# A change to a kernel

A Trainium2 kernel in raw Bass. Each change is traced through the code before it is run; then its result is given, and at the end why.

## The inputs

From the reference program:

~~~python
kernel_name = 'mk_gnn_ffn_d1_gnn_r8_7d8d88'
~~~

The reference program's inputs, by name, type and shape:

~~~text
x: float32 [1250, 512]
src: int32 [40000]
dst: int32 [40000]
L0_gnn_W1: float32 [512, 16]
L0_gnn_b1: float32 [16]
L0_gnn_W2: float32 [16, 512]
L0_gnn_b2: float32 [512]
L0_ffn_Wr: float32 [512, 8]
L0_ffn_br: float32 [8]
L0_ffn_W1: float32 [8, 512, 256]
L0_ffn_b1: float32 [8, 256]
L0_ffn_W2: float32 [8, 256, 512]
L0_ffn_b2: float32 [8, 512]
~~~

## The kernel

This version passes the check below. Parts that the changes do not touch are left out, as marked.

~~~python
import concourse.bass as bass
from concourse import mybir
from contextlib import ExitStack, nullcontext
F32 = mybir.dt.float32
BF16 = mybir.dt.bfloat16
I16 = mybir.dt.int16
I32 = mybir.dt.int32
ALU = mybir.AluOpType
ACT = mybir.ActivationFunctionType
X = mybir.AxisListType.X
N = 1250
D = 512
P = 128
NT = 10
TAIL = N - (NT - 1) * P
NC, KE = 320, 125
NB, GB = NC // 2, 4
NG, GC = NB // GB, 2 * GB
WD = 12
MC = NT * WD
WIDTH = [8] * (NG // 2) + [10] * (NG // 4) + [WD] * (NG // 4)
SPANS = [8] * (NC // 16) + [4] * (NC // 8)
NS = len(SPANS)
SW = 40
CW = NT * P + SW
RING = 4
XB = 20
LAG = 2
PR = 5
SROWS = 80
WS = 40
NWS, MS = NT * P // WS, NT * WS
NE, HID = 8, 256
SLOTS = (N - NE) // P + NE
ROW = D + 4
NOBODY = 1 << 20
EPS = 1e-5
GH = 16
G48 = 3 * GH
WC = GH + 8
def program(nc, x, edges, order, ends, gW1, gb1, gW2, gb2, Wr, br, fW1, fb1, fW2, fb2, out):
    ctx = ExitStack()
    with ctx:
        def sb(name, shape, dt):
            return ctx.enter_context(nc.sbuf_tensor(name, shape, dt))
        def sem(name):
            return ctx.enter_context(nc.semaphore(name))
        routed = nc.dram_tensor("routed", [SLOTS * P, ROW], F32, kind="Internal").ap()
        xt = sb("xt", [P, NT, ROW], F32)
        w1 = sb("w1", [P, NE, 4, HID], F32)
        w2 = sb("w2", [P, NE, 2, D], F32)
        b1t = sb("b1t", [P, 2, NE], F32)
        b2f = sb("b2f", [P, NE, D], F32)
        ct = [sb("ct0", [P, NT, CW], BF16), sb("ct1", [P, NT, NT * P], BF16)]
        oh = sb("oh", [KE, RING, GB, P, 2], BF16)
        mvr = sb("mv", [P, 4800], BF16)
        mv = mvr[0:KE, 0:RING * GB * MC * 2].rearrange("p (n k) -> p n k", n=RING)
        ir2 = sb("ir2", [KE, P, 2], I16)
        im2 = {w: sb(f"im{w}", [KE, NT * w, 2], I16) for w in (8, 10, WD)}
        R16 = sb("R16", [KE, NC], I16)
        Q16 = sb("Q16", [KE, NC], I16)
        G16 = sb("G16", [KE, NC], I16)
        badI = sb("badI", [1, 2], I32)
        vio = sb("vio", [P, NT], F32)
        odd = sb("odd", [P, 3], F32)
        onesf = sb("onesf", [P, P], F32)
        identf = sb("identf", [P, P], F32)
        identb = sb("identb", [P, P], BF16)
        upper = sb("upper", [P, P], BF16)
        onesb = sb("onesb", [P, P], BF16)
        zerob = sb("zerob", [P, P], BF16)
        zeros = zerob[:, 0:1].to_broadcast([P, NT * SW])
        s48 = sb("s48", [G48, GH], F32)
        w0 = sb("w0", [P, 4, WC], F32)
        wc = sb("wc", [P, 4, WC], F32)
# ... lines 76 to 104 left out
        def cut(region, n, cursor):
            a = region[:, cursor[0]:cursor[0] + n]
            cursor[0] += n
            return a
# ... lines 109 to 123 left out
        unord = cut(c1, 500, at)[0:SROWS, :]
        inrow = cut(c1, 501, at)[0:SROWS, :]
        top = cut(c1, 4, at)
        at = [0]
        xs12 = cut(c1, 12 * ROW, at).rearrange("p (j c) -> p j c", j=12)
        c0 = ct[0][:, :, :].rearrange("p q d -> p (q d)").bitcast(F32)
        at = [0]
        hp = cut(c0, 2 * HID, at).rearrange("p (a h) -> p a h", a=2)
        hT = cut(c0, 2 * HID, at).rearrange("p (a h) -> p a h", a=2)
        yb = cut(c0, 4 * D, at).rearrange("p (a d) -> p a d", a=4)
        tw = xs5[0:KE, 0, 0:MS].bitcast(I16).rearrange("p (k two) -> p k two", two=2)
        K16 = xs5[0:KE, 1, 0:NC // 2].bitcast(I16)
        mvs = mvr[0:KE, 0:4 * MS * 2].rearrange("p (n a k c) -> p n a k c", a=2, k=MS, c=2)
        def xs(j):
            return xs12[:, j, :] if j < 12 else xs5[:, j - 12, :]
        PS = [ctx.enter_context(nc.psum_tensor(f"ps{i}", [P, 512], F32)) for i in range(8)]
        pH = PS[6][:, 0:NT * WC].rearrange("p (q f) -> p q f", q=NT)
        pCs = PS[6][:, 0:WC]
        pWz = PS[6][0:G48, 0:NE]
        pBz = PS[6][:, NE:2 * NE]
        pX = [PS[0], PS[1], PS[3], PS[7]]
        pZ = PS[7][:, 0:NT * GH].rearrange("p (q f) -> p q f", q=NT)
        pOut = PS[7][:, 0:NT]
        pBad = PS[5][0:1, 0:1]
        pDeg = PS[3][:, 0:NT]
        pA = [PS[4], PS[5], PS[2]]
        def span(s):
            return PS[s % PR][:, 0:NT * SW].rearrange("p (q i) -> p q i", q=NT)
        ABLK = [(0, 512), (512, 1024), (1024, 1280)]
        pLg = PS[6][:, 0:NT * NE].rearrange("p (q e) -> p q e", q=NT)
        pRk = PS[7][:, 0:NT * NE].rearrange("p (q e) -> p q e", q=NT)
        pCn = PS[3][:, 0:NE]
        s_edge = sem("s_edge")
        s_end = sem("s_end")
        s_x = [sem(f"s_xl{i}") for i in range(4)]
        s_gw = sem("s_gw")
        s_w1 = sem("s_w1")
        s_w2 = sem("s_w2")
        s_it = sem("s_it")
        s_init = sem("s_init")
        s_pad = sem("s_pad")
        s_cst = sem("s_cst")
        s_s48 = sem("s_s48")
        s_pl = sem("s_pl")
        s_dv = sem("s_dv")
        s_key = sem("s_key")
        s_pl2 = sem("s_pl2")
        s_zc = sem("s_zc")
        s_base = sem("s_base")
        s_hq = sem("s_hq")
        s_bn = sem("s_bn")
        s_ba = sem("s_ba")
        s_nw = sem("s_nw")
        s_cs = sem("s_cs")
        s_w2t = sem("s_w2t")
        s_wc = sem("s_wc")
        s_wz = sem("s_wz")
        s_xr = sem("s_xr")
        s_ve = sem("s_ve")
        s_sq = sem("s_sq")
        s_xp = sem("s_xp")
        s_xe = sem("s_xe")
        s_h = sem("s_h")
        s_xb = sem("s_xb")
        s_gen = sem("s_gen")
        s_free = sem("s_free")
        s_blk = sem("s_blk")
        s_ev = sem("s_ev")
        s_car = sem("s_car")
        s_vio = sem("s_vio")
        s_bad = sem("s_bad")
        s_flag = sem("s_flag")
        s_sgen = sem("s_sgen")
        s_sfree = sem("s_sfree")
        s_swin = sem("s_swin")
        s_sc = sem("s_sc")
        s_sk = sem("s_sk")
        s_sdeg = sem("s_sdeg")
        s_sve = sem("s_sve")
        s_ssq = sem("s_ssq")
        s_deg = sem("s_deg")
        s_h3 = sem("s_h3")
        s_ag = sem("s_ag")
        s_age = sem("s_age")
        s_z = sem("s_z")
        s_o = sem("s_o")
        s_x1 = sem("s_x1")
        s_st = sem("s_st")
        s_lg = sem("s_lg")
        s_oho = sem("s_oho")
        s_rk = sem("s_rk")
        s_pos = sem("s_pos")
        s_te = sem("s_te")
        s_scat = sem("s_scat")
        s_xs = [sem(f"s_xs{j}") for j in range(SLOTS)]
        s_f0 = sem("s_f0")
        s_ft = sem("s_ft")
# ... lines 221 to 229 left out
        def chain(eng, s):
            n = [0]
            def link(ins):
                n[0] += 1
                ins.then_inc(s, 1)
                eng.wait_ge(s, n[0])
            return link
        def bad(eng, name):
            r = eng.alloc_register(name)
            eng.wait_ge(s_flag, 1)
            eng.load([r], badI[0:1, 0:1])
            return r
        def chosen(eng, name):
            regs = [eng.alloc_register(f"{name}_e{j}") for j in range(SLOTS + 1)]
            eng.wait_ge(s_te, 1)
            eng.load(regs, tei[0:1, 0:SLOTS + 1])
            return [eng.snap(r, min_val=0, max_val=NE - 1) for r in regs[:SLOTS]], regs[SLOTS]
        def holds(eng, empty, j):
            return nullcontext() if j < NT else eng.If_lt(empty, SLOTS - j)
        def places(eng, regs, table, i, most):
            eng.load(regs, table[0:1, i:i + len(regs)])
            return [eng.snap(r, min_val=0, max_val=most) for r in regs]
        @block.sync
        def _(eng):
            eng.dma_start(eI.rearrange("p a c two -> p (a c two)").bitcast(I32), edges.rearrange("p a c -> p (a c)")).then_inc(s_edge, 16)
            eng.dma_start(bnd, ends[0:1, :].broadcast_to([P, NC])).then_inc(s_edge, 16)
            eng.dma_start(lastI, ends[1:2, :]).then_inc(s_end, 16)
            eng.dma_start(dI, order).then_inc(s_end, 16)
            eng.dma_start(w0[:, :, 0:GH], gW1.rearrange("(k p) f -> p k f", p=P)).then_inc(s_gw, 16)
            eng.dma_start(b2g[:, :], gb2.rearrange("(a d) -> a d", a=1).broadcast_to([P, D])).then_inc(s_gw, 16)
            eng.dma_start(b1g[:, :], gb1.rearrange("(a d) -> a d", a=1).broadcast_to([P, GH])).then_inc(s_gw, 16)
            for i in range(3):
                eng.dma_start(w2g[i * GH:(i + 1) * GH, :], gW2).then_inc(s_gw, 16)
            eng.dma_start(w0[:, :, GH:WC], Wr.rearrange("(k p) e -> p k e", p=P)).then_inc(s_gw, 16)
            eng.dma_start(w2g[G48:G48 + 1, :], gb2.rearrange("(a d) -> a d", a=1)).then_inc(s_gw, 16)
            eng.dma_start(brb[:, :], br.rearrange("(a e) -> a e", a=1).broadcast_to([P, NE])).then_inc(s_gw, 16)
            for i in range(4):
                eng.wait_ge(s_x[i], 16)
            for e in range(NE):
                eng.dma_start(w1[:, e, :, :], fW1[e].rearrange("(k p) h -> p k h", p=P)).then_inc(s_w1, 16)
            for e in range(NE):
                eng.dma_start(w2[:, e, :, :], fW2[e].rearrange("(k p) o -> p k o", p=P)).then_inc(s_w2, 16)
            eng.dma_start(b1t[:, :, :], fb1).then_inc(s_w2, 16)
            eng.dma_start(b2f[:, :, :], fb2.rearrange("(a e) o -> a e o", a=1).broadcast_to([P, NE, D])).then_inc(s_w2, 16)
            eng.wait_ge(s_it, 1)
            for j in range(SLOTS):
                eng.dma_start(routed[j * P:(j + 1) * P, :], initr[:, :]).then_inc(s_init, 16)
            eng.wait_ge(s_scat, 16 * NT)
            empty = chosen(eng, "sp")[1]
            for j in range(SLOTS):
                with holds(eng, empty, j):
                    eng.dma_start(xs(j), routed[j * P:(j + 1) * P, :]).then_inc(s_xs[j], 16)
            for j in range(SLOTS):
                with holds(eng, empty, j):
                    eng.wait_ge(s_out[j % 4], 16 * (j // 4 + 1))
        @block.gpsimd
        def _(eng):
            eng.memset(identf[:, :], 0.0).then_inc(s_pl, 1)
            eng.memset(onesf[:, :], 1.0).then_inc(s_pl, 1)
            eng.iota(ir2[:, :, :], [[1, P], [0, 2]], base=0, channel_multiplier=0).then_inc(s_cst, 1)
            for w in im2:
                eng.iota(im2[w][:, :, :], [[WD, NT], [1, w], [0, 2]], base=0, channel_multiplier=0).then_inc(s_cst, 1)
            eng.wait_ge(s_pl, 2)
            eng.affine_select(out=identf[:, :], in_=identf[:, :], compare_op=ALU.not_equal, fill=1.0,
                              base=0, pattern=[[-1, P]], channel_multiplier=1).then_inc(s_cst, 1)
            for g in (0, NG // 2, 3 * NG // 4):
                eng.memset(lim[:, GC * g:NC], SW - WIDTH[g]).then_inc(s_pl2, 1)
                eng.wait_ge(s_pl2, g // (NG // 4) - (g > 0) + 1)
            eng.memset(odd[:, :], 0.0).then_inc(s_pl2, 1)
            eng.wait_ge(s_edge, 32)
            eng.tensor_copy(firsts, bnd[0:1, :]).then_inc(s_pl2, 1)
            eng.wait_ge(s_pl2, 5)
            for a, z, n in ((0, NC // 2, 8), (NC // 2, NC, 4)):
                m = (z - a) // n
                f = firsts[:, a:z].rearrange("p (s c) -> p s c", c=n)
                eng.tensor_tensor(off[:, a:z].rearrange("p (s c) -> p s c", c=n), f,
                                  f[:, :, 0:1].to_broadcast([1, m, n]), ALU.subtract).then_inc(s_pl2, 1)
                eng.tensor_copy(baseI[:, SPANS.index(n):SPANS.index(n) + m], f[:, :, 0]).then_inc(s_pl2, 1)
            eng.wait_ge(s_pl2, 9)
            for g in (0, NG // 2, 3 * NG // 4):
                c = slice(GC * g, GC * (g + WIDTH.count(WIDTH[g])))
                last = eng.tensor_scalar(offI[:, c], off[:, c], 0.0, float(SW - WIDTH[g]), ALU.max, ALU.min)
                last.then_inc(s_base, 1)
            eng.memset(ct[0][:, 6:NT, :].rearrange("p q d -> p (q d)").bitcast(F32), 0.0).then_inc(s_zc, 1)
            eng.memset(initr[:, 0:D + 2], 0.0).then_inc(s_pl, 1)
            eng.memset(initr[:, D + 2:ROW].bitcast(I32), NOBODY).then_inc(s_it, 1)
            eng.memset(xt[:, :, D + 3:ROW], 0.0).then_inc(s_pl, 1)
            eng.memset(identb[:, :], 0.0).then_inc(s_pl, 1)
            eng.memset(onesb[:, :], 1.0).then_inc(s_pl, 1)
            eng.memset(zerob[:, :], 0.0).then_inc(s_pl, 1)
            eng.memset(s48[:, :], 0.0).then_inc(s_pl, 1)
            eng.memset(upper[:, :], 1.0).then_inc(s_pl, 1)
            eng.memset(valid[:, :], 1.0).then_inc(s_pl, 1)
            eng.wait_ge(s_pl, 10)
            eng.affine_select(out=identb[:, :], in_=identb[:, :], compare_op=ALU.not_equal, fill=1.0,
                              base=0, pattern=[[-1, P]], channel_multiplier=1).then_inc(s_cst, 1)
            eng.affine_select(out=upper[:, :], in_=upper[:, :], compare_op=ALU.is_gt, fill=0.0,
                              base=0, pattern=[[1, P]], channel_multiplier=-1).then_inc(s_cst, 1)
            eng.iota(iotae[:, :, :], [[0, NT], [1, NE]], base=0, channel_multiplier=0,
                     allow_small_or_imprecise_dtypes=True).then_inc(s_cst, 1)
            eng.iota(k128[:, :, :], [[0, NE], [P, NT]], base=0, channel_multiplier=0,
                     allow_small_or_imprecise_dtypes=True).then_inc(s_cst, 1)
            eng.iota(iotaj[:, :, :], [[1, SLOTS], [0, NE]], base=0, channel_multiplier=0,
                     allow_small_or_imprecise_dtypes=True).then_inc(s_cst, 1)
            eng.iota(xt[:, :, D + 2].bitcast(I32), [[P, NT]], base=0, channel_multiplier=1).then_inc(s_cst, 1)
            for i in range(3):
                eng.affine_select(out=s48[:, :], in_=s48[:, :], compare_op=ALU.not_equal, fill=1.0,
                                  base=-GH * i, pattern=[[-1, GH]], channel_multiplier=1).then_inc(s_s48, 1)
                eng.wait_ge(s_s48, i + 1)
            eng.affine_select(out=valid[:, :], in_=valid[:, :], compare_op=ALU.is_gt, fill=0.0,
                              base=N, pattern=[[-P, NT]], channel_multiplier=-1).then_inc(s_cst, 1)
            eng.wait_ge(s_end, 32)
            eng.wait_ge(s_base, 3)
            eng.tensor_copy(lasts, lastI).then_inc(s_pl2, 1)
            eng.tensor_tensor(off, off, lim, ALU.subtract).then_inc(s_pl2, 1)
            eng.tensor_copy(inrow, dI).then_inc(s_pl2, 1)
            eng.wait_ge(s_pl2, 12)
            eng.tensor_tensor(unord, inrow[:, 0:500], inrow[:, 1:501], ALU.subtract).then_inc(s_pl2, 1)
            eng.tensor_tensor(spn, lasts, firsts, ALU.subtract).then_inc(s_pl2, 1)
            eng.tensor_scalar(off, off, 0.0, None, ALU.max).then_inc(s_pl2, 1)
            eng.wait_ge(s_pl2, 13)
            eng.tensor_scalar(unord, unord, 0.0, None, ALU.max).then_inc(s_pl2, 1)
            eng.wait_ge(s_pl2, 16)
            eng.tensor_tensor(spn, spn, lim, ALU.add).then_inc(s_pl2, 1)
            eng.wait_ge(s_pl2, 17)
            eng.tensor_scalar(spn, spn, 1.0 - SW, 0.0, ALU.add, ALU.max).then_inc(s_pl2, 1)
            eng.wait_ge(s_pl2, 18)
            eng.tensor_tensor(spn, spn, off, ALU.add).then_inc(s_pl2, 1)
            eng.wait_ge(s_gw, 16 * 9)
            for q in range(NT):
                eng.wait_ge(s_bn, q + 1)
                eng.wait_ge(s_xp, q + 1)
                eng.tensor_tensor(xt[:, q, 0:D], xt[:, q, 0:D], b2g[:, :], ALU.add).then_inc(s_xb, 1)
            eng.wait_ge(s_init, 16 * SLOTS)
            eng.wait_ge(s_st, 1)
            eng.wait_ge(s_pos, 1)
            for q in range(NT):
                r = N - q * P if q == NT - 1 else P
                eng.indirect_dma_start(
                    out=routed, out_offset=bass.IndirectOffsetOnAxis(ap=posi[0:r, q:q + 1], axis=0),
                    in_=xt[0:r, q, :], in_offset=None).then_inc(s_scat, 16)
            empty = chosen(eng, "pool")[1]
            for j in range(SLOTS):
                with holds(eng, empty, j):
                    eng.wait_ge(s_f2, j + 1)
                    eng.indirect_dma_start(
                        out=out, out_offset=bass.IndirectOffsetOnAxis(ap=xs(j)[:, D + 2:D + 3].bitcast(I32), axis=0),
                        in_=yb[:, j % 4, :], in_offset=None, bounds_check=N - 1, oob_is_err=False).then_inc(s_out[j % 4], 16)
        @block.scalar
        def _(eng):
            eng.wait_ge(s_edge, 32)
            for i in range(3):
                eng.dma_start(xt[:, 3 * i:3 * i + 3, 0:D],
                              x[3 * i * P:(3 * i + 3) * P, :].rearrange("(q p) d -> p q d", p=P)).then_inc(s_x[i], 16)
            eng.wait_ge(s_pad, 1)
            eng.dma_start(xt[0:N - 9 * P, 9, 0:D], x[9 * P:N, :]).then_inc(s_x[3], 16)
            def transposed(n):
                eng.wait_ge(s_xp, n + 1)
                if n >= 2:
                    eng.wait_ge(s_h, n - 1)
                eng.activation(xnT[:, n % 2, :], PS[5][:, :], ACT.Copy).then_inc(s_xe, 1)
            eng.wait_ge(s_cs, 2)
            eng.activation(w2t[:, :, :], PS[5][:, 0:4 * (G48 + 1)].rearrange("p (k f) -> p k f", k=4), ACT.Copy).then_inc(s_w2t, 1)
            regs = [eng.alloc_register(f"act_b{i}") for i in range(15)]
            eng.wait_ge(s_zc, 2)
            eng.wait_ge(s_base, 3)
            for s in range(NS):
                if s % 15 == 0:
                    base = places(eng, regs, baseI, s, N - 1)
                if s == 36:
                    eng.wait_ge(s_ve, 1)
                    eng.activation(sm[:, 1, :], sm[:, 0, :], ACT.Sqrt).then_inc(s_sq, 1)
                for n in range(NT):
                    if sum(SPANS[:s]) <= 2 * (XB + 8 * n + 5) < sum(SPANS[:s + 1]):
                        transposed(n)
                eng.wait_ge(s_blk, s + 1)
                eng.wait_ge(s_ev, s)
                eng.activation(ct[0][:, :, bass.ds(base[s % 15] + 1, SW - 1)], span(s)[:, :, 1:SW], ACT.Copy).then_inc(s_ev, 1)
            eng.wait_ge(s_ve, 2)
            eng.activation(sm[:, 1, :], sm[:, 0, :], ACT.Sqrt).then_inc(s_sq, 1)
            with eng.If_ne(bad(eng, "act_bad"), 0):
                eng.wait_ge(s_sve, 1)
                eng.activation(sm[:, 1, :], sm[:, 0, :], ACT.Sqrt).then_inc(s_ssq, 1)
            for layer in range(2):
                for i, (a, b) in enumerate(ABLK):
                    eng.wait_ge(s_ag, 3 * layer + i + 1)
                    eng.activation(aggT[0:G48, a:b], pA[i][0:G48, 0:b - a], ACT.Copy).then_inc(s_age, 1)
            eng.wait_ge(s_ve, 3)
            eng.activation(sm[:, 1, :], sm[:, 0, :], ACT.Sqrt).then_inc(s_sq, 1)
            def routed_t(j):
                eng.wait_ge(s_ft, j + 1)
                if j >= 2:
                    eng.wait_ge(s_fh, j - 1)
                eng.activation(xnT[:, j % 2, :], PS[j % 2][:, :], ACT.Copy).then_inc(s_fx, 1)
            def relu(j):
                eng.wait_ge(s_fp, j + 1)
                if j >= 2:
                    eng.wait_ge(s_fy, j - 1)
                for m in range(2):
                    last = eng.activation(hT[:, j % 2, m * P:(m + 1) * P], PS[4 + j % 2][:, m * P:(m + 1) * P],
                                          ACT.Relu, bias=b1t[:, m, ex[j]])
                last.then_inc(s_fr, 1)
            eng.wait_ge(s_w2, 16 * (NE + 2))
            ex, empty = chosen(eng, "act")
            ex = [bass.ds(e, 1) for e in ex]
            routed_t(0)
            for j in range(SLOTS + 1):
                if j >= 1:
                    with holds(eng, empty, j - 1):
                        relu(j - 1)
                if j + 1 < SLOTS:
                    with holds(eng, empty, j + 1):
                        routed_t(j + 1)
        @block.tensor
        def _(eng):
            between = {}
            def weights(k):
                if k == 0:
                    eng.wait_ge(s_gw, 16 * 9)
                last = eng.matmul(pCs, onesf[:, :], w0[:, k, :], start=k == 0, stop=k == 3)
                if k == 3:
                    last.then_inc(s_cs, 1)
            def across(k):
                n = G48 + 1
                last = eng.transpose(PS[5][:, k * n:(k + 1) * n], w2g[:, k * P:(k + 1) * P], identf[0:n, 0:n])
                if k == 3:
                    last.then_inc(s_cs, 1)
            def shares(k):
                if k == 0:
                    eng.wait_ge(s_wc, 2)
                if k < 4:
                    eng.matmul(pWz, w2t[:, k, 0:G48], wc[:, k, GH:WC], start=k == 0, stop=k == 3)
                else:
                    last = eng.matmul(pBz, onesf[:, :], wb[:, k - 4, :], start=k == 4, stop=k == 7)
                    if k == 7:
                        last.then_inc(s_wz, 1)
            def turned(n, k):
                if k == 0:
                    if n % 3 == 0:
                        eng.wait_ge(s_x[n // 3], 16)
                    if n == NT - 1:
                        eng.wait_ge(s_pad, 1)
                    if n == 0:
                        eng.wait_ge(s_w2t, 1)
                    eng.wait_ge(s_xe, n)
                last = eng.transpose(PS[5][:, k * P:(k + 1) * P], xt[:, n, k * P:(k + 1) * P], identf[:, :])
                if k == 3:
                    last.then_inc(s_xp, 1)
            def times(n, k):
                if k == 0:
                    if n == 0:
                        eng.wait_ge(s_wc, 4)
                    eng.wait_ge(s_xe, n + 1)
                last = eng.matmul(pH[:, n, :], xnT[:, n % 2, k * P:(k + 1) * P], wc[:, k, :], start=k == 0, stop=k == 3)
                if k == 3:
                    last.then_inc(s_h, 1)
            eng.wait_ge(s_cst, 5)
            for k in range(4):
                weights(k)
            for k in range(4):
                across(k)
            for k in range(8):
                between[XB - 8 + k] = (shares, k)
            for k in range(4):
                for n in range(NT):
                    between[XB + 8 * n + k] = (turned, n, k)
                    between[XB + 8 * n + 12 + k] = (times, n, k)
            regs = [eng.alloc_register(f"pe_o{i}") for i in range(GC)]
            eng.wait_ge(s_cst, 12)
            eng.wait_ge(s_base, 3)
            s = at = 0
            for g in range(NG):
                offs = places(eng, regs, offI, GC * g, SW - WIDTH[g])
                eng.wait_ge(s_gen, g + 1)
                if g == 0:
                    eng.wait_ge(s_hq, 1)
                rows = mv[:, g % RING, 0:GC * NT * WIDTH[g]].rearrange("p (b k c) -> p b k c", b=GB, c=2)
                for i in range(GC):
                    c = GC * g + i
                    one = oh[:, g % RING, i // 2, :, i % 2]
                    if at == 0:
                        if s >= PR:
                            eng.wait_ge(s_car, s - PR + 1)
                        eng.matmul(PS[s % PR][:, 0:NT * SW], zerob[:, :], zeros, start=True, stop=False)
                    last = eng.matmul(span(s)[:, :, bass.ds(offs[i], WIDTH[g])], one,
                                      rows[:, i // 2, :, i % 2].rearrange("p (q i) -> p q i", q=NT),
                                      start=False, stop=at == SPANS[s] - 1)
                    at += 1
                    if at == SPANS[s]:
                        last.then_inc(s_blk, 1)
                        s, at = s + 1, 0
                    last = eng.matmul(pOut, one, hq[:, :, c], start=c == 0, stop=c == NC - 1)
                    if i == GC - 1:
                        last.then_inc(s_free, 1)
                    if i % 2 == 1 and c // 2 in between:
                        between[c // 2][0](*between[c // 2][1:])
            def degrees(cs):
                for k in range(NT):
                    for q in range(NT):
                        for c in cs:
                            last = eng.matmul(pDeg[:, k:k + 1], c[:, q, k * P:(k + 1) * P], onesb[:, 0:1],
                                              start=q == 0 and c is cs[0], stop=q == NT - 1 and c is cs[-1])
                return last
            eng.wait_ge(s_ev, NS)
            eng.wait_ge(s_car, NS)
            degrees(ct[0:1]).then_inc(s_deg, 1)
            eng.wait_ge(s_vio, 3)
            for k in range(3):
                last = eng.matmul(pBad, odd[:, k:k + 1], onesf[:, 0:1], start=k == 0, stop=k == 2)
            last.then_inc(s_bad, 1)
            flag = bad(eng, "pe_bad")
            with eng.If_ne(flag, 0):
                ps = PS[0]
                with eng.Fori(0, NWS) as t:
                    eng.wait_ge(s_sc, eng.snap(t * 3 + 1))
                    eng.matmul(ps[:, 0:2], zerob[:, :], onesb[:, 0:2], start=True, stop=True, skip_group_check=True)
                    with eng.Fori(0, NC // 4) as b:
                        n = eng.snap(t * (NC // 4) + b)
                        eng.wait_ge(s_sgen, n + 1)
                        for i in range(4):
                            last = eng.matmul(ps[:, 0:MS], oh[:, n % 2, i // 2, :, i % 2], mvs[:, n % 2, i // 2, :, i % 2],
                                              start=False, stop=True, skip_group_check=True)
                        last.then_inc(s_sfree, 1)
                    eng.matmul(ps[:, 0:2], zerob[:, :], onesb[:, 0:2], start=False, stop=True,
                               skip_group_check=True).then_inc(s_swin, 1)
                eng.wait_ge(s_sc, 3 * NWS + 1)
                degrees(ct).then_inc(s_sdeg, 1)
            def aggregate(cs):
                for i, (a, b) in enumerate(ABLK):
                    o = pA[i][0:G48, 0:b - a]
                    for q in range(NT):
                        for c in cs:
                            eng.matmul(o, h3[:, q, :], c[:, q, a:b], start=q == 0 and c is cs[0], stop=False)
                    for k in range(a // P, b // P):
                        last = eng.matmul(pA[i][0:G48, k * P - a:(k + 1) * P - a], h3[:, k, :], identb[:, :],
                                          start=False, stop=k == b // P - 1)
                    last.then_inc(s_ag, 1)
            for layer in range(2):
                eng.wait_ge(s_h3, layer + 1)
                with eng.If_ne(flag, 0):
                    aggregate(ct)
                with eng.Else():
                    aggregate(ct[0:1])
                for k in range(NT):
                    eng.wait_ge(s_age, 3 * layer + 1 + k // 4)
                    if layer == 0:
                        last = eng.matmul(pZ[:, k, :], aggT[0:G48, k * P:(k + 1) * P], s48[:, :], start=True, stop=True)
                    else:
                        if k >= 4:
                            eng.wait_ge(s_x1, k - 3)
                        eng.matmul(pX[k % 4][:, :], aggT[0:G48, k * P:(k + 1) * P], w2g[0:G48, :], start=True, stop=True)\
                           .then_inc(s_o, 1)
# ... lines 582 to 592 left out
            def feed(j):
                eng.wait_ge(s_f0, j + 1)
                if j >= 2:
                    eng.wait_ge(s_fx, j - 1)
                for k in range(4):
                    last = eng.transpose(PS[j % 2][:, k * P:(k + 1) * P], xn[:, j % 2, k * P:(k + 1) * P], identf[:, :])
                last.then_inc(s_ft, 1)
            def up(j):
                eng.wait_ge(s_fx, j + 1)
                if j >= 2:
                    eng.wait_ge(s_f1, j - 1)
                for k in range(4):
                    last = eng.matmul(PS[2 + j % 2][:, 0:HID], xnT[:, j % 2, k * P:(k + 1) * P], w1[:, ex[j], k, :],
                                      start=k == 0, stop=k == 3)
                last.then_inc(s_fh, 1)
            def turn(j):
                eng.wait_ge(s_f1, j + 1)
                if j >= 2:
                    eng.wait_ge(s_fr, j - 1)
                for k in range(2):
                    last = eng.transpose(PS[4 + j % 2][:, k * P:(k + 1) * P], hp[:, j % 2, k * P:(k + 1) * P], identf[:, :])
                last.then_inc(s_fp, 1)
            def down(j):
                eng.wait_ge(s_fr, j + 1)
                if j >= 2:
                    eng.wait_ge(s_f2, j - 1)
                for k in range(2):
                    last = eng.matmul(PS[6 + j % 2][:, :], hT[:, j % 2, k * P:(k + 1) * P], w2[:, ex[j], k, :],
                                      start=k == 0, stop=k == 1)
                last.then_inc(s_fy, 1)
# ... lines 623 to 640 left out
        def _(eng):
# ... lines 642 to 652 left out
            eng.tensor_tensor(G16[:, :], G16[:, :], bnd[0:KE, :], ALU.subtract).then_inc(s_key, 1)
            eng.wait_ge(s_cst, 4)
            eng.wait_ge(s_key, 4)
            def newton(r, n, link):
                v, s, a = sm[:, 0, 0:n], sm[:, 1, 0:n], sm[:, 2, 0:n]
                y = sm[:, 3, 0:n]
                link(eng.reciprocal(y, s))
                link(eng.tensor_tensor(a, y, y, ALU.mult))
                link(eng.tensor_tensor(a, a, v, ALU.mult))
                link(eng.tensor_scalar(a, a, -0.5, 1.5, ALU.mult, ALU.add))
                link(eng.tensor_tensor(r, y, a, ALU.mult))
            v, s, a, y, r = (sm[:, i, :] for i in (0, 1, 2, 3, 4))
            first = [lambda: eng.reciprocal(y, s),
                     lambda: eng.tensor_tensor(a, y, y, ALU.mult),
                     lambda: eng.tensor_tensor(a, a, v, ALU.mult),
                     lambda: eng.tensor_scalar(a, a, -0.5, 1.5, ALU.mult, ALU.add),
                     lambda: eng.tensor_tensor(r, y, a, ALU.mult)]
            regs = [eng.alloc_register(f"dve_b{i}") for i in range(15)]
            base = [None]
            def carry(s):
                if s == 0:
                    eng.wait_ge(s_base, 3)
                if s % 15 == 0:
                    base[0] = places(eng, regs, baseI, s, N - 1)
                eng.wait_ge(s_ev, s + 1)
                eng.wait_ge(s_car, s)
                col = ct[0][:, :, bass.ds(base[0][s % 15], 1)]
                eng.tensor_tensor(col, col, span(s)[:, :, 0:1], ALU.add).then_inc(s_car, 1)
            def onehot(g, o, w, i2, k):
                c = slice(GC * g, GC * (g + 1))
                return eng.tensor_tensor(
                    o, i2[:, :, :].unsqueeze(1).to_broadcast([KE, GB, w, 2]),
                    k[:, c].rearrange("p (b c) -> p b c", c=2).unsqueeze(2).to_broadcast([KE, GB, w, 2]), ALU.is_equal)
            eng.wait_ge(s_pad, 1)
            done = 0
            for g in range(NG + LAG):
                if RING <= g < NG:
                    eng.wait_ge(s_free, g - RING + 1)
                if g < NG:
                    onehot(g, oh[:, g % RING], P, ir2, R16)
                if done < NS and sum(SPANS[:done + 1]) <= GC * (g - LAG) + GC // 2:
                    carry(done)
                    done += 1
                if g < NG:
                    n = NT * WIDTH[g]
                    onehot(g, mv[:, g % RING, 0:GC * n].rearrange("p (b k c) -> p b k c", b=GB, c=2), n,
                           im2[WIDTH[g]], G16).then_inc(s_gen, 1)
                while done < NS and sum(SPANS[:done + 1]) <= GC * (g - LAG + 1):
                    carry(done)
                    done += 1
                if g == 0:
                    for q in range(NT):
                        last = eng.tensor_scalar(hq[:, q, :], Q16[:, :], q, None, ALU.is_equal)
                    last.then_inc(s_hq, 1)
                q = g // 2 - 3
                if 0 <= q < NT and g % 2 == 0:
                    if q % 3 == 0:
                        eng.wait_ge(s_x[q // 3], 16)
                    eng.bn_stats(st[:, q, :], xt[:, q, 0:D]).then_inc(s_bn, 1)
                if 0 <= q < NT and g % 2 == 1:
                    eng.wait_ge(s_bn, q + 1)
                    eng.bn_aggr(ag[:, q, :], st[:, q, :]).then_inc(s_ba, 1)
                if g == 27:
                    eng.wait_ge(s_ba, NT)
                    eng.tensor_scalar(sm[:, 0, :], ag[:, :, 1], EPS, None, ALU.add).then_inc(s_ve, 1)
                k = g - 31
                if 0 <= k < len(first):
                    eng.wait_ge(s_sq, 1)
                    eng.wait_ge(s_nw, k)
                    first[k]().then_inc(s_nw, 1)
                if g == 2:
                    eng.wait_ge(s_cs, 1)
                    eng.scalar_tensor_tensor(out=wc[:, :, :], in0=pCs.unsqueeze(1).to_broadcast([P, 4, WC]), scalar=-1.0 / D,
                                             in1=w0[:, :, :], op0=ALU.mult, op1=ALU.add).then_inc(s_wc, 1)
                if g == 3:
                    eng.wait_ge(s_wc, 1)
                    eng.wait_ge(s_w2t, 1)
                    eng.tensor_tensor(wb[:, :, :], wc[:, :, GH:WC], w2t[:, :, G48:G48 + 1].to_broadcast([P, 4, NE]), ALU.mult).then_inc(s_wc, 1)
                if g == 8:
                    eng.wait_ge(s_wz, 1)
                    eng.tensor_copy(wz[:, :], pWz).then_inc(s_wc, 1)
                    eng.tensor_copy(bz[:, :], pBz).then_inc(s_wc, 1)
                if g == 37:
                    eng.wait_ge(s_h, NT)
                    eng.wait_ge(s_wc, 4)
                    eng.tensor_tensor(xr[:, :, :], pH[:, :, GH:WC], bz[:, :].unsqueeze(1).to_broadcast([P, NT, NE]), ALU.add).then_inc(s_xr, 1)
            eng.wait_ge(s_pl2, 19)
            eng.tensor_reduce(odd[0:SROWS, 1:2], unord, X, ALU.max).then_inc(s_vio, 1)
            eng.tensor_reduce(odd[0:1, 2:3], spn, X, ALU.max).then_inc(s_vio, 1)
            eng.wait_ge(s_free, NG)
            link(eng.tensor_scalar(vio[:, :], pOut, 256.0, None, ALU.is_gt))
            eng.tensor_reduce(odd[:, 0:1], vio[:, :], X, ALU.max).then_inc(s_vio, 1)
            eng.wait_ge(s_deg, 1)
            eng.tensor_scalar(sm[:, 0, :], pDeg, 1.0, None, ALU.add).then_inc(s_ve, 1)
            eng.wait_ge(s_bad, 1)
            eng.tensor_copy(badI[:, 0:1], pBad).then_inc(s_flag, 1)
            flag = bad(eng, "dve_bad")
            eng.wait_ge(s_sq, 2)
            dinv = sm[:, 5, :]
            newton(dinv, NT, link)
            with eng.If_ne(flag, 0):
                slink = chain(eng, s_sk)
                slink(eng.scalar_tensor_tensor(out=K16, in0=tI, scalar=float(NT), in1=Q16[:, :],
                                               op0=ALU.mult, op1=ALU.add))
                for a in range(0, MS, MC):
                    n = min(MC, MS - a)
                    last = eng.tensor_scalar(tw[:, a:a + n, :], im2[WD][:, 0:n, :], float(a), None, ALU.add)
                slink(last)
                eng.sem_inc(s_sfree, 2)
                eng.sem_inc(s_sc, 1)
                with eng.Fori(0, NWS) as t:
                    with eng.Fori(0, NC // 4) as b:
                        n = eng.snap(t * (NC // 4) + b)
                        eng.wait_ge(s_sfree, n + 1)
                        for o, w, i2, k in ((oh[:, n % 2, 0:2], P, ir2, R16), (mvs[:, n % 2], MS, tw, K16)):
                            last = eng.tensor_tensor(
                                o, i2[:, :, :].unsqueeze(1).to_broadcast([KE, 2, w, 2]),
                                k[:, bass.ds(b * 4, 4)].rearrange("p (b c) -> p b c", c=2).unsqueeze(2).to_broadcast([KE, 2, w, 2]),
                                ALU.is_equal)
                        last.then_inc(s_sgen, 1)
                    eng.wait_ge(s_sgen, eng.snap(t * (NC // 4) + NC // 4))
                    eng.tensor_scalar(tw[:, :, :], tw[:, :, :], float(MS), None, ALU.add).then_inc(s_sc, 1)
                    eng.wait_ge(s_swin, t + 1)
                    p = PS[0][:, 0:MS].rearrange("p (i q) -> p q i", q=NT)
                    to = bass.ds(t * WS, WS)
                    eng.tensor_copy(ct[0][:, :, to], p).then_inc(s_sc, 1)
                    eng.wait_ge(s_sc, eng.snap(t * 3 + 3))
                    eng.tensor_tensor(ct[1][:, :, to], p, ct[0][:, :, to], ALU.subtract).then_inc(s_sc, 1)
                eng.wait_ge(s_sdeg, 1)
                eng.tensor_scalar(sm[:, 0, :], pDeg, 1.0, None, ALU.add).then_inc(s_sve, 1)
                eng.wait_ge(s_ssq, 1)
                newton(dinv, NT, slink)
            db = dinv.unsqueeze(2).to_broadcast([P, NT, GH])
            def split(a):
                link(eng.tensor_copy(h3[:, :, 0:GH], a))
                link(eng.tensor_tensor(gsm[:, 1], a, h3[:, :, 0:GH], ALU.subtract))
                link(eng.tensor_copy(h3[:, :, GH:2 * GH], gsm[:, 1]))
                eng.tensor_tensor(h3[:, :, 2 * GH:G48], gsm[:, 1], h3[:, :, GH:2 * GH], ALU.subtract).then_inc(s_h3, 1)
# ... lines 791 to 858 left out
            def ready(j):
                eng.wait_ge(s_xs[j], 16)
                if j >= 2:
                    eng.wait_ge(s_ft, j - 1)
                eng.tensor_scalar(xn[:, j % 2, :], xs(j)[:, 0:D], xs(j)[:, D:D + 1], xs(j)[:, D + 1:D + 2],
                                  ALU.mult, ALU.add).then_inc(s_f0, 1)
            def hidden(j):
                eng.wait_ge(s_fh, j + 1)
                if j >= 2:
                    eng.wait_ge(s_fp, j - 1)
                eng.tensor_copy(hp[:, j % 2, :], PS[2 + j % 2][:, 0:HID]).then_inc(s_f1, 1)
            def final(j):
                eng.wait_ge(s_fy, j + 1)
                if j >= 4:
                    eng.wait_ge(s_out[j % 4], 16 * (j // 4))
                y = yb[:, j % 4, :]
                link(eng.tensor_tensor(y, PS[6 + j % 2][:, :], b2f[:, ex[j], :], ALU.add))
                eng.tensor_tensor(y, y, xs(j)[:, 0:D], ALU.add).then_inc(s_f2, 1)
# ... lines 877 to 889 left out
_INS = ["x", "src", "dst", "ends", "L0_gnn_W1", "L0_gnn_b1", "L0_gnn_W2", "L0_gnn_b2", "L0_ffn_Wr", "L0_ffn_br",
        "L0_ffn_W1", "L0_ffn_b1", "L0_ffn_W2", "L0_ffn_b2"]
def kernel(**inputs):
# ... lines 893 to 898 left out
    for name in _INS:
# ... lines 900 to 911 left out
        args.append(nc.dram_tensor(f"in_{name}", a.shape, _mybir.dt.from_np(a.dtype), kind="ExternalInput").ap())
    args.append(nc.dram_tensor("out_0", (N, D), F32, kind="ExternalOutput").ap())
# ... lines 914 to 917 left out
~~~

## The check

Each version is built for the chip and then run in the instruction-level simulator with its race detector on. The run must end, and the outputs must be finite and agree with the reference within bounds. A version can fail by a data race, a semaphore race, a deadlock, NaN or inf, wrong values, a read of memory that it has not written, or a refusal by the build. The simulator fills memory that was never written with NaN and refuses most reads of bytes that still belong to an earlier tile. The race detector takes semaphore waits and drains, with what follows from them, as order. Queue order serves between TensorE's matmuls and transposes, except in the row-tile case below; on another engine it does not order a compute instruction's write after an earlier compute instruction's read, whatever the distance. It also counts as data races, when nothing orders them, two engines on one PSUM bank and 32-partition quadrant, reads included; two matmuls from different row tiles of one tiling mode into one bank and quadrant; and two Pool instructions in which different Q7 cores both read or both write the same 16 partitions, the cores being counted from each operand's start partition. A wait on an engine's compute instruction covers its earlier compute instructions. Most reads of SBUF or PSUM bytes last written under another tensor's name are refused, padding included.

## Change 1, to the kernel above

~~~diff
--- before.py
+++ after.py
@@ -24,7 +24,7 @@
 SW = 40
 CW = NT * P + SW
 RING = 4
-XB = 20
+XB = 28
 LAG = 2
 PR = 5
 SROWS = 80
@@ -169,6 +169,7 @@
         s_key = sem("s_key")
         s_pl2 = sem("s_pl2")
         s_zc = sem("s_zc")
+        s_zero = sem("s_zero")
         s_base = sem("s_base")
         s_hq = sem("s_hq")
         s_bn = sem("s_bn")
@@ -284,6 +285,7 @@
                     eng.wait_ge(s_out[j % 4], 16 * (j // 4 + 1))
         @block.gpsimd
         def _(eng):
+            eng.memset(zerob[:, :], 0.0).then_inc(s_zero, 1)
             eng.memset(identf[:, :], 0.0).then_inc(s_pl, 1)
             eng.memset(onesf[:, :], 1.0).then_inc(s_pl, 1)
             eng.iota(ir2[:, :, :], [[1, P], [0, 2]], base=0, channel_multiplier=0).then_inc(s_cst, 1)
@@ -316,11 +318,10 @@
             eng.memset(xt[:, :, D + 3:ROW], 0.0).then_inc(s_pl, 1)
             eng.memset(identb[:, :], 0.0).then_inc(s_pl, 1)
             eng.memset(onesb[:, :], 1.0).then_inc(s_pl, 1)
-            eng.memset(zerob[:, :], 0.0).then_inc(s_pl, 1)
             eng.memset(s48[:, :], 0.0).then_inc(s_pl, 1)
             eng.memset(upper[:, :], 1.0).then_inc(s_pl, 1)
             eng.memset(valid[:, :], 1.0).then_inc(s_pl, 1)
-            eng.wait_ge(s_pl, 10)
+            eng.wait_ge(s_pl, 9)
             eng.affine_select(out=identb[:, :], in_=identb[:, :], compare_op=ALU.not_equal, fill=1.0,
                               base=0, pattern=[[-1, P]], channel_multiplier=1).then_inc(s_cst, 1)
             eng.affine_select(out=upper[:, :], in_=upper[:, :], compare_op=ALU.is_gt, fill=0.0,
@@ -396,7 +397,7 @@
             for s in range(NS):
                 if s % 15 == 0:
                     base = places(eng, regs, baseI, s, N - 1)
-                if s == 36:
+                if s == 42:
                     eng.wait_ge(s_ve, 1)
                     eng.activation(sm[:, 1, :], sm[:, 0, :], ACT.Sqrt).then_inc(s_sq, 1)
                 for n in range(NT):
@@ -451,6 +452,8 @@
                     last.then_inc(s_cs, 1)
             def across(k):
                 n = G48 + 1
+                if k == 0:
+                    eng.wait_ge(s_cst, 5)
                 last = eng.transpose(PS[5][:, k * n:(k + 1) * n], w2g[:, k * P:(k + 1) * P], identf[0:n, 0:n])
                 if k == 3:
                     last.then_inc(s_cs, 1)
@@ -483,19 +486,17 @@
                 last = eng.matmul(pH[:, n, :], xnT[:, n % 2, k * P:(k + 1) * P], wc[:, k, :], start=k == 0, stop=k == 3)
                 if k == 3:
                     last.then_inc(s_h, 1)
-            eng.wait_ge(s_cst, 5)
             for k in range(4):
-                weights(k)
-            for k in range(4):
-                across(k)
+                between[4 + k] = (weights, k)
+                between[8 + k] = (across, k)
             for k in range(8):
-                between[XB - 8 + k] = (shares, k)
+                between[XB - 4 + k] = (shares, k)
             for k in range(4):
                 for n in range(NT):
                     between[XB + 8 * n + k] = (turned, n, k)
                     between[XB + 8 * n + 12 + k] = (times, n, k)
             regs = [eng.alloc_register(f"pe_o{i}") for i in range(GC)]
-            eng.wait_ge(s_cst, 12)
+            eng.wait_ge(s_zero, 1)
             eng.wait_ge(s_base, 3)
             s = at = 0
             for g in range(NG):
@@ -530,6 +531,7 @@
                             last = eng.matmul(pDeg[:, k:k + 1], c[:, q, k * P:(k + 1) * P], onesb[:, 0:1],
                                               start=q == 0 and c is cs[0], stop=q == NT - 1 and c is cs[-1])
                 return last
+            eng.wait_ge(s_cst, 12)
             eng.wait_ge(s_ev, NS)
             eng.wait_ge(s_car, NS)
             degrees(ct[0:1]).then_inc(s_deg, 1)
@@ -704,7 +706,7 @@
                     for q in range(NT):
                         last = eng.tensor_scalar(hq[:, q, :], Q16[:, :], q, None, ALU.is_equal)
                     last.then_inc(s_hq, 1)
-                q = g // 2 - 3
+                q = g // 2 - 4
                 if 0 <= q < NT and g % 2 == 0:
                     if q % 3 == 0:
                         eng.wait_ge(s_x[q // 3], 16)
@@ -712,27 +714,27 @@
                 if 0 <= q < NT and g % 2 == 1:
                     eng.wait_ge(s_bn, q + 1)
                     eng.bn_aggr(ag[:, q, :], st[:, q, :]).then_inc(s_ba, 1)
-                if g == 27:
+                if g == 29:
                     eng.wait_ge(s_ba, NT)
                     eng.tensor_scalar(sm[:, 0, :], ag[:, :, 1], EPS, None, ALU.add).then_inc(s_ve, 1)
-                k = g - 31
+                k = g - 33
                 if 0 <= k < len(first):
                     eng.wait_ge(s_sq, 1)
                     eng.wait_ge(s_nw, k)
                     first[k]().then_inc(s_nw, 1)
-                if g == 2:
+                if g == 4:
                     eng.wait_ge(s_cs, 1)
                     eng.scalar_tensor_tensor(out=wc[:, :, :], in0=pCs.unsqueeze(1).to_broadcast([P, 4, WC]), scalar=-1.0 / D,
                                              in1=w0[:, :, :], op0=ALU.mult, op1=ALU.add).then_inc(s_wc, 1)
-                if g == 3:
+                if g == 5:
                     eng.wait_ge(s_wc, 1)
                     eng.wait_ge(s_w2t, 1)
                     eng.tensor_tensor(wb[:, :, :], wc[:, :, GH:WC], w2t[:, :, G48:G48 + 1].to_broadcast([P, 4, NE]), ALU.mult).then_inc(s_wc, 1)
-                if g == 8:
+                if g == 10:
                     eng.wait_ge(s_wz, 1)
                     eng.tensor_copy(wz[:, :], pWz).then_inc(s_wc, 1)
                     eng.tensor_copy(bz[:, :], pBz).then_inc(s_wc, 1)
-                if g == 37:
+                if g == 38:
                     eng.wait_ge(s_h, NT)
                     eng.wait_ge(s_wc, 4)
                     eng.tensor_tensor(xr[:, :, :], pH[:, :, GH:WC], bz[:, :].unsqueeze(1).to_broadcast([P, NT, NE]), ALU.add).then_inc(s_xr, 1)
~~~

### Trace

1. The diff in order.
- `XB` goes from 20 to 28. This moves `turned`, `times`, `shares` and ACT's `transposed`.
- There is a new semaphore `s_zero`. The memset of `zerob` becomes Pool's first instruction and increments it; the old memset on `s_pl` goes, and `wait_ge(s_pl, 10)` becomes 9.
- ACT's first Sqrt moves from s == 36 to s == 42.
- `across(0)` gains `wait_ge(s_cst, 5)`, and the one ahead of the prologue goes.
- `weights` and `across` (PS[6], PS[5]) move into `between` at 4..7 and 8..11.
- `shares` is keyed at `XB - 4 + k`, formerly `XB - 8 + k`.
- PE's wait for `s_cst` 12 moves from before the g loop to before `degrees`, and `s_zero` 1 takes its place.
- On DVE, bn_stats and bn_aggr move by two g, 27 becomes 29, 31 becomes 33, 2 becomes 4, 3 becomes 5, 8 becomes 10, and 37 becomes 38.

2. Pool counts. Do nine increments of `s_pl` remain? They are identf, onesf, initr, the xt pad, identb, onesb, s48, upper and valid, which is 9. `wait_ge(s_pl, 2)` still sees identf and onesf, since nothing else increments `s_pl` before it. `s_zero` has one increment and one wait for 1. These counts close.

3. Who writes `zerob` and `onesf` before PE reads them? The opening matmul of each span reads `zerob` behind `wait_ge(s_zero, 1)`, and that memset is its only printed writer. `weights(0)` reads `onesf` with no `s_cst` wait of its own. PE has by then passed `wait_ge(s_base, 3)`, and those Pool instructions follow Pool's own `wait_ge(s_pl, 2)`, which includes the onesf memset. `across(0)` reads `identf` behind `s_cst` 5, whose fifth increment is the affine_select of identf (1 for ir2, 3 for im2, 1 for identf).

4. Does dropping the early `s_cst` 12 expose an operand? In the g loop PE's matmuls and transposes read `zerob`, `oh`, `mv`, `hq`, `w0`, `w2g`, `identf`, `onesf`, `xt`, `xnT`, `wc`, `wb` and `w2t`. None of these is identb, onesb or upper. `xt[:, n, 0:D]` does not meet the iota at column D+2. `degrees` uses `onesb` and follows the moved wait.

5. First trips of the g loop, with GC = 8 and four `c // 2` values per g. `weights` runs at 4..7, so g = 1, and `across` at 8..11, so g = 2. ACT waits for `s_cs` 2 before any span. DVE's `carry(0)` runs at g = 2 in the while (8 <= 8·(2−2+1) = 8), after the third `s_gen` has been issued. PE can therefore complete g = 2, raise `s_cs` to 2, and let ACT produce `s_w2t` and then `s_ev` 1. No cycle arises here. DVE at g = 4 waits for `s_cs` 1 and gives `s_wc` 1; at g = 5 it gives `s_wc` 2.

6. PSUM banks there. Spans use PS[0..4]. `across` writes PS[5], ACT reads it after `s_cs` 2, and `turned(0, 0)` waits for `s_w2t` before it writes that bank again. `pCs` in PS[6] is read by DVE at g = 4, and `shares(0)` waits for `s_wc` 2 before writing PS[6]. Those accesses are ordered.

7. The keys of `between`. The lines are `between[XB - 4 + k] = (shares, k)` for k in range(8), then `between[XB + 8 * n + k] = (turned, n, k)`. With XB = 28 the first loop fills 24..31. For n = 0 the second fills 28..31. Do both entries survive? `between = {}` is a plain dict holding one tuple per key, so the later assignment replaces the earlier one. Keys 28, 29, 30 and 31 end as `(turned, 0, 0..3)`, and `shares` 4, 5, 6 and 7 are gone. Before the change the keys were 12..19 against `turned` from 20, which did not meet.

8. Other overlaps. `turned` n takes 28+8n..31+8n and `times` n takes 40+8n..43+8n. Both start at 4 mod 8 or 0 mod 8 respectively: `turned` gives 28, 36, ..., 100, and `times` gives 40, 48, ..., 112. They are disjoint, and the last key, 115, is below 160. Keys 4..11 are free too. The only overlap is 28..31.

9. What the lost calls carried. In `shares`, `if k == 7: last.then_inc(s_wz, 1)` is the only printed increment of `s_wz`, and k = 7 is never called. The matmuls into `pBz` are never issued either. `shares` 0..3 still run at 24..27 in g = 6 and signal nothing.

10. Following the waits. At g = 10 DVE issues `s_gen` 11 and then executes `eng.wait_ge(s_wz, 1)` with `s_wz` = 0. PE reaches `c // 2` = 40, also in g = 10, where `times(0, 0)` executes `eng.wait_ge(s_wc, 4)`. `s_wc` stands at 2, since its third and fourth increments are DVE's copies of `pWz` and `pBz` after the blocked wait. PE stops there for ever and DVE stops on `s_wz`. ACT then runs out of `s_blk`, and Pool waits for `s_bn` and later `s_xp`. Part of PE's text is left out (582 to 592, 623 to 640), but it lies after the g loop in program order, so PE cannot reach it.

11. The later moves, briefly. bn_stats q = g//2 − 4 covers g = 8..27, and g = 29 waits for `s_ba` 10, which would be satisfied. ACT's Sqrt at s == 42 waits for `s_ve` 1 from g = 29. In counts alone, that span ends at c = 160 + 4·23 = 252, in g = 31, and carry(42) comes at g = 33. The last `times` is at 115, g = 28, ahead of DVE's g = 38. Apart from bn_stats at g = 8 and 10 and bn_aggr at g = 9, none of these is reached.

12. Weighing. The overwritten keys are fixed in Python while the program is built, so the missing increment is missing on every schedule. No race or unwritten read was found in the accesses before g = 10, and the copy of `pBz` is never reached because it is behind the wait. The forecast is a hang, with DVE waiting on `s_wz` and PE on `s_wc` at g = 10.

Verdict before the run: it deadlocks (chance of passing: 2 in 100).

### Result

The version deadlocked.

~~~text
DeadlockException: Deadlock detected!
simulate(): machine quiescent with 9 timeline(s) still parked — deadlock:
  The program has branches, so an instruction said to be still to come may never run.
  Core 0: DVE is stuck at I-6353 (TensorCopy, kernel.py:735): s_wz (Sem128) is 0 and must be >= 1. Nothing found on this core adds to it.
  Core 0: PE is stuck at I-2352 (EventSemaphore, just before kernel.py:486): s_wc (Sem127) is 2 and must be >= 4. DVE I-6353 (TensorCopy, kernel.py:735) would add 1, but DVE is stuck at it; 1 more instruction would add to it.
  Core 0: SP is stuck at I-106 (EventSemaphore, just before kernel.py:246): s_scat (Sem165) is 0 and must be >= 160. PL I-346 (DMACopy, kernel.py:369) would add 16, but comes 18 instructions after I-318, where PL is stuck; 9 more instructions would add to it.
  Core 0: PL is stuck at I-318 (EventSemaphore, just before kernel.py:363): s_bn (Sem122) is 2 and must be >= 3. DVE I-6377 (BNStats, kernel.py:713) would add 1, but comes 13 instructions after I-6353, where DVE is stuck; 17 more instructions would add to it.
  Core 0: ACT is stuck at I-643 (EventSemaphore, just before kernel.py:408): s_blk (Sem138) is 10 and must be >= 11. PE I-2390 (Matmult, kernel.py:515) would add 1, but comes 20 instructions after I-2352, where PE is stuck; 49 more instructions would add to it.
~~~

## Trying a fix

Steps 7, 9 and 10 found this: DVE I-6353 sees `s_wz` 0, needing 1; PE I-2352 consequently sees `s_wc` 2, needing 4. The new `XB - 4` set it off. Eight free keys ending before `turned` at 28 are needed; `XB - 8` supplies 20..27.

~~~diff
--- before.py
+++ after.py
@@ -491,5 +491,5 @@
                 between[8 + k] = (across, k)
             for k in range(8):
-                between[XB - 4 + k] = (shares, k)
+                between[XB - 8 + k] = (shares, k)
             for k in range(4):
                 for n in range(NT):
~~~

Keys 20..27 meet neither `across`, ending at 11, nor `turned`, starting at 28, so `shares(7)` raises `s_wz` in g = 6, before DVE's g = 10. The new risk is `shares(0)` waiting for `s_wc` 2 in g = 5; DVE supplies it there after `s_gen` 6, and its carry needs only span 3, finished in g = 3. Later waits also close in counts; left-out lines leave a small risk. Chance of passing: 93 in 100.

The patched version passed the check.

The disjoint keys keep all eight `shares` calls, and the run, which could not end without it, confirms that `s_wz` is raised; the patched version was not run on a chip. The patch cures the fault and gives up only the later key for `shares`. The cause's "Eight free keys ending before `turned` at 28 are needed" is too strict: keys 32 to 35 are also free, and `shares` 4 to 7 there would precede `times(0, 0)` at 40.

## Why change 1 failed

The rule comes from the code: `between` holds one tuple per key, so two loops that fill it need disjoint keys. Before the change, 12 to 19 against 20 kept them apart. The increment is absent from the program, so a chip would hang too. That is not run, but the Trainium skill's page on debugging hangs names unsatisfiable semaphore waits as a cause.

The trace in hindsight. Step 7 decided it by listing the keys of both loops and finding 28 to 31 assigned twice; steps 9 and 10 tied the lost call to the waits. Pool's stop at `s_bn` 2 fits bn_stats having run only at g = 8 and g = 10, and ACT's `s_blk` of 10 fits ten spans of 8 ending at c = 79. Step 11 has span 42 end at c = 252; its last chunk is 251, still in g = 31. The pass of the patched version supports, in the simulator, what steps 2 to 6 and 11 say of the moved `zerob` memset, the later `s_cst` 12 and the shifted DVE work. The left-out PE lines after the g loop carried no weight in the deadlock.

To carry over. When work is placed in a dict keyed by loop position and an offset changes, list the key ranges of every loop that fills it; an overlap silently drops calls, and any semaphore increment they carry goes with them.
